# A change to a kernel

A Trainium2 kernel in raw Bass. Each change is traced through the code before it is run; then its result is given, and at the end why.

## The inputs

From the reference program:

~~~python
kernel_name = 'mk_vit_tower_cls_d1_tok_img768_r4_0d3323'
~~~

The reference program's inputs, by name, type and shape:

~~~text
x: float32 [16, 128, 128, 3]
cls_tok: float32 [1, 1, 192]
L0_tok_W: float32 [768, 192]
L0_tok_b: float32 [192]
L0_attn_w_qkv: float32 [192, 768]
L0_attn_temp: float32 [12, 1]
L0_attn_w_out: float32 [768, 192]
L0_attn_b_out: float32 [192]
L0_ffn_ln1_g: float32 [192]
L0_ffn_ln1_b: float32 [192]
L0_ffn_W1: float32 [768, 192]
L0_ffn_b1: float32 [768]
L0_ffn_ln2_g: float32 [768]
L0_ffn_ln2_b: float32 [768]
L0_ffn_W2: float32 [192, 768]
L0_ffn_b2: float32 [192]
L0_ffn_sparsity: float32 []
~~~

## The kernel

This version passes the check below. Parts that the changes do not touch are left out, as marked.

~~~python
from contextlib import ExitStack
import numpy as np
import concourse.bass as bass
from concourse import mybir
from concourse.alu_op_type import AluOpType as ALU
ACT = mybir.ActivationFunctionType
AX = mybir.AxisListType
F32 = mybir.dt.float32
BF16 = mybir.dt.bfloat16
I32 = mybir.dt.int32
F16 = mybir.dt.float16
U16 = mybir.dt.uint16
P = 128
# ... lines 14 to 16 left out
D = 192
HALF = D // 2
HID = 768
C = HID // P
HEADS = 12
IPT = P // PATCHES
TILES = BATCH // IPT
EPS = 1e-5
N_W = HID * D
WCOLS = N_W // P
HI_ROUNDS = 15
LO_ROUNDS = 16
ROUNDS = HI_ROUNDS + LO_ROUNDS
FOLD = SEQ // 2
BIG = 3.0e38
ROUND_MAGIC = 1.5 * 2.0 ** 23
# ... lines 33 to 41 stand in the diff
def head_row(h):
    c = h // 2
    return 32 * (c % 4) + 2 * (c // 4) + h % 2
def vit_block(nc, x_t, cls_tok, tok_w, rows3, w_qkv, temp_cols, w_out, ln1_gb, w1_flat, w1_t, b1,
              ln2_gb, w2_t, sparsity, head_cols, rows_ident, out):
    ctx = ExitStack()
    with ctx:
        def sb(name, shape, dt=F32):
            return ctx.enter_context(nc.sbuf_tensor(name, shape, dt))
        def pb(name, shape, dt=F32):
            return ctx.enter_context(nc.psum_tensor(name, shape, dt))
        def sem(name):
            return ctx.enter_context(nc.semaphore(name))
        x_sb = sb("x_sb", [P, TILES, C, P])
        tokw_sb = sb("tokw_sb", [P, C, D])
        rows3_sb = sb("rows3_sb", [P, 3, D])
        tokb_sb, bout_sb, b2_sb = (rows3_sb[:, i, :] for i in range(3))
        wqkv_sb = sb("wqkv_sb", [HALF, 2, HID])
        wout_sb = sb("wout_sb", [P, C, D])
# ... lines 61 to 68 left out
        ones = sb("ones", [P, P])
# ... lines 70 to 73 left out
        h0 = sb("h0", [P, TILES, D])
        h0c = sb("h0c", [BATCH, D])
        hn = sb("hn", [P, 2, D])
# ... lines 77 to 99 left out
        h1 = sb("h1", [P, TILES, D])
        h1c = sb("h1c", [BATCH, D])
        yn = sb("yn", [P, 2, D])
        ync = sb("ync", [BATCH, D])
# ... lines 104 to 107 left out
        w1q = sb("w1q", [HALF + 1, 2, HID])
        w1t_sb = sb("w1t_sb", [HALF, 2, HID])
# ... lines 110 to 117 stand in the diff
        crow = sb("crow", [P, D])
        gl = sb("gl", [P, 2, C, P + BATCH])
# ... lines 120 to 123 left out
        fin = sb("fin", [P, 2, D])
        w1f_sb = sb("w1f_sb", [P, WCOLS])
        w2f_sb = sb("w2f_sb", [P, C, D])
        w2f = w2f_sb[:, :, :].rearrange("p c n -> p (c n)")
        flat = [w1f_sb[:, :], w2f]
        absw = sb("absw", [P, 2, WCOLS])
        hi16 = sb("hi16", [P, 2, WCOLS], U16)
        lo16 = sb("lo16", [P, 2, WCOLS], U16)
        wide = sb("wide", [P, 2, WCOLS])
        cmask = sb("cmask", [P, 2, WCOLS], BF16)
        asum = sb("asum", [P, 2])
        part = sb("part", [P, 4], F16)
        signs = sb("signs", [P, WCOLS - ONES_COLS], BF16)
        cand_off = sb("cand_off", [P, 2])
        cand = sb("cand", [P, 2])
        turn = sb("turn", [P, 2])
        stepc = sb("stepc", [P, 1])
# ... lines 141 to 146 stand in the diff
        ps_w = pb("ps_w", [P, 2, 512])
        ps_b = pb("ps_b", [P, 2, 512])
        ps_l = pb("ps_l", [P, 512])
        ps_o = pb("ps_o", [P, 512])
        ps_t = pb("ps_t", [P, 512])
# ... lines 152 to 157 stand in the diff
        row_in = sem("row_in")
        flat_in = [sem("w1_flat_in"), sem("w2_flat_in")]
        q_in = sem("q_in")
        wqkv_in = sem("wqkv_in")
        attn_in = sem("attn_in")
        ffn_in = sem("ffn_in")
# ... lines 164 to 166 left out
        h0_ready = sem("h0_ready")
# ... lines 168 to 170 left out
        hn_turned = sem("hn_turned")
        hT_ready = sem("hT_ready")
# ... lines 173 to 216 left out
        abs_done = sem("abs_done")
        halves_ready = sem("halves_ready")
        q_step = sem("q_step")
        cand_ready = sem("cand_ready")
        mask_ready = sem("mask_ready")
        part_done = sem("part_done")
        part_copied = sem("part_copied")
# ... lines 224 to 237 stand in the diff
        rows_done = sem("rows_done")
        rows_ready = sem("rows_ready")
        N_ATTN = 3
        N_FFN = 4
        CLS = TILES
# ... lines 243 to 250 stand in the diff
            return t, CLS_WITH if t == CLS else t, col, n, h1c[:] if t == CLS else h1[:, t, :]
        def last_job(t):
# ... lines 253 to 255 left out
        def stores_before(i, j):
            return sum(1 if t == CLS else IPT for t, _, _ in JOBS[i:j:2])
        @block.sync
        def _(sp):
            sp.dma_start(x_sb[:, 0], x_t[0]).then_inc(x_in[0], 16)
            sp.dma_start(flat[0], w1_flat).then_inc(flat_in[0], 16)
            sp.dma_start(h0c[:], cls_tok.partition_broadcast(BATCH)).then_inc(row_in, 16)
            sp.dma_start(rows3_sb[:], rows3.partition_broadcast(P)).then_inc(row_in, 16)
# ... lines 264 to 268 left out
            sp.dma_start(w1t_sb[:], w1_t).then_inc(ffn_in, 16)
            sp.dma_start(w1q[HALF:HALF + 1, 1, :], b1).then_inc(ffn_in, 16)
            sp.dma_start(ln1gb_sb[:], ln1_gb).then_inc(ffn_in, 16)
            sp.dma_start(ln2gb_sb[:], ln2_gb).then_inc(ffn_in, 16)
            for i, (t, _, n) in enumerate(JOBS):
# ... lines 274 to 280 left out
            for i in range(2):
                sp.wait_ge(stored[i], 16 * stores_before(i, NJ))
# ... lines 283 to 289 stand in the diff
            return ps_w if j % 2 == 0 else ps_b
        def contract_bank(j):
            return ps_t if j % 2 == 0 else ps_o
# ... lines 293 to 295 left out
        def _(pe):
            def count(r, both=False):
                pe.wait_ge(mask_ready, r + 1)
                for m in range(2):
                    chunks = MCH if both or m == 0 else ONES_CH
                    for k in range(chunks):
                        last = nc.tensor.matmul(cnt_part[:, m:m + 1], cmask[:, m, k * P:(k + 1) * P],
                                                twos_bf[:, 0:1], start=(k == 0), stop=(k == chunks - 1))
                last.then_inc(part_done, 1)
            def total(r, both=False):
                pe.wait_ge(part_copied, r + 1)
                if not both:
                    nc.tensor.matmul(cnt_all, ones_bf[:], half_n[:], start=True, stop=False)
                    nc.tensor.matmul(cnt_all, ones_bf[:], part[:, 0:2], start=False, stop=False)
                    last = nc.tensor.matmul(cnt_all, ones_bf[:], part[:, 2:4], start=False, stop=True)
                else:
                    last = nc.tensor.matmul(cnt_all, ones_bf[:], part[:, 0:4:3], start=True, stop=True)
                last.then_inc(count_done, 1)
            def embed(t, ks):
# ... lines 315 to 322 stand in the diff
                    last = nc.tensor.matmul(dst, x_sb[:, t, k, :], tokw_sb[:, k, :],
                                            start=(k == 0), stop=(k == C - 1))
                if ks[-1] == C - 1:
                    last.then_inc(tok_done, 1)
            def turn_hn(f):
                n = BATCH if f == 0 else P
                pe.wait_ge(hn_ready, f + 1)
                if f >= 2:
                    pe.wait_ge(hT_ready, f - 1)
                for k in range(2):
                    last = nc.tensor.transpose(turn_bank(f)[0:HALF, k * P:k * P + n],
                                               hn[0:n, f % 2, k * HALF:(k + 1) * HALF], ident[0:n, 0:n])
                last.then_inc(hn_turned, 1)
            def project(t, cs):
                if cs[0] == 0:
                    pe.wait_ge(hT_ready, t + 2)
                    if t == 0:
                        pe.wait_ge(wqkv_in, 16)
                    else:
                        pe.wait_ge(w_copied, t)
                n = P + 1 if t == 0 else P
                at = t * P + (t > 0)
                for c in cs:
                    for k in range(2):
                        last = nc.tensor.matmul(ps_w[:, c // 3, (c % 3) * n:(c % 3 + 1) * n],
                                                wqkv_sb[:, k, c * P:(c + 1) * P], hT_all[:, k, at:at + n],
                                                start=(k == 0), stop=(k == 1))
                if cs[-1] == C - 1:
# ... lines 351 to 357 stand in the diff
                        j = 2 * (c % 3) + b
                        g = 32 * (c % 4)
                        last = nc.tensor.matmul(ps_l[g:g + 32, b * SEQ:(b + 1) * SEQ],
# ... lines 361 to 363 left out
            def spread(t, cs):
                if cs[0] == 0:
                    pe.wait_ge(pi_ready, t + 1)
                    if t == 0:
                        pe.wait_ge(h0_ready, TILES)
# ... lines 369 to 371 left out
                for c in cs:
                    last = nc.tensor.matmul(ps_b[:, c // 3, (c % 3) * 2 * (SEQ + 1):(c % 3 + 1) * 2 * (SEQ + 1)],
# ... lines 374 to 377 left out
            def combine(t, cs):
# ... lines 379 to 384 left out
                for c in cs:
                    last = nc.tensor.matmul(ps_o[:, 0:D], oT[:, t % 2, c, :], wout_sb[:, c, :],
# ... lines 387 to 389 left out
            def combine_cls():
                pe.wait_ge(ocls_ready, TILES)
                pe.wait_ge(h1_ready, TILES)
                for c in range(C):
                    last = nc.tensor.matmul(ps_o[0:BATCH, 0:D], ocls[:, c, :], wout_sb[:, c, :],
                                            start=(c == 0), stop=(c == C - 1))
                last.then_inc(out_done, 1)
            def beta_row():
                pe.wait_ge(tern_step, 4)
                pe.wait_ge(bet_ready, 1)
                for c in range(C):
                    nc.tensor.matmul(ps_t[:, 0:D], bet_b[:, c, :], w2q[:, c, :], start=(c == 0), stop=(c == C - 1))
            def column_sums():
                pe.wait_ge(w2g_ready, C)
                for c in range(C):
                    last = nc.tensor.matmul(ps_t[:, D:2 * D], ones[:], w2g[:, c, 0:D],
# ... lines 406 to 425 left out
            def hidden(t):
                n = width(t)
                pe.wait_ge(yT_ready, 2 * (t + 1))
                if t == 0:
                    pe.wait_ge(tern_step, 2)
# ... lines 431 to 441 left out
            def contract(i):
# ... lines 443 to 451 left out
                for c in range(C):
                    nc.tensor.matmul(dst[0:n, 0:D + 1], gl[:, ht % 2, c, at:at + n], w2g[:, c, :],
                                     start=(c == 0), stop=(c == C - 1))
                pe.wait_ge(gsum_ready, ht + 1)
                nc.tensor.matmul(dst[0:n, D + 1:D + 2], gsum[:, ht % 2, at:at + n], ones[:, 0:1],
                                 start=True, stop=True).then_inc(ffn_done, 1)
            pe.wait_ge(ones_set, 4)
# ... lines 459 to 507 stand in the diff
                if s >= 2:
                    combine(s - 2, range(2, 3))
# ... lines 510 to 527 stand in the diff
            combine(TILES - 2, range(C))
            turn_yn(1)
# ... lines 530 to 537 left out
            for t in range(1, TILES):
# ... lines 539 to 542 left out
                    contract(last_job(t) - 1)
                if t + 2 < TILES:
# ... lines 545 to 552 stand in the diff
            act.dma_start(hcols_sb[:], head_cols).then_inc(attn_in, 16)
            def signs_of(r):
                act.wait_ge(cand_ready, cands(r))
                if r == 0:
                    act.wait_ge(halves_ready, 2)
                keys = hi16 if r < HI_ROUNDS else lo16
                with nc.allow_low_precision(reason="whole numbers up to WCOLS are exact in float16"):
                    nc.scalar.activation(signs[:], keys[:, 1, ONES_COLS:], ACT.Sign, bias=cand[:, 1:2], scale=-1.0,
                                         accum_out=part[:, 1:2])
# ... lines 562 to 595 left out
            def exps(t):
                act.wait_ge(nmx_ready, t + 1)
                for b in range(IPT):
                    nc.scalar.activation(ex[:, b, :], ps_l[:, b * SEQ:(b + 1) * SEQ], ACT.Exp, bias=nmx[:, b:b + 1],
                                         accum_out=sm[:, b:b + 1]).then_inc(exp_done, 1)
            def scale_pi(t):
# ... lines 602 to 604 left out
                for b in range(IPT):
                    nc.scalar.activation(pi[:, b, 0:SEQ], ex[:, b, :], ACT.Copy, scale=rsm[:, b:b + 1],
                                         accum_out=sp[:, 0, b:b + 1]).then_inc(pi_scaled, 1)
# ... lines 608 to 619 left out
            def gamma_w2():
                act.wait_ge(gb_ready, 2)
                act.wait_ge(tern_step, 4)
                for c in range(C):
                    nc.scalar.activation(w2g[:, c, 0:D], w2q[:, c, :], ACT.Copy, scale=gb2_s[:, 0, c:c + 1])\
                        .then_inc(w2g_ready, 1)
            for r in range(EARLY):
                signs_of(r)
                copy_part(r)
            for t in range(TILES):
                r = EARLY + t
# ... lines 631 to 633 left out
                if t == PROJECT_0 + 1:
                    act.wait_ge(w_done, 1)
                    nc.scalar.copy(wcls[:], ps_w[:, :, 0:3 * (P + 1)].rearrange("p k (c n) -> p k c n", n=P + 1)
                                   [:, :, :, P]).then_inc(wcls_copied, 1)
# ... lines 638 to 671 stand in the diff
            gamma_w2()
# ... lines 673 to 675 left out
        def _(pool):
            def rstd_front(f):
# ... lines 678 to 682 left out
                nc.gpsimd.tensor_scalar(rs0[0:n, i, 0:1], mv0[0:n, i, 1:2], EPS, None, ALU.add).then_inc(rs0_step, 1)
# ... lines 684 to 686 left out
            def add_bias(f):
                pool.wait_ge(hn_ready, f + 1)
                if f == 0:
                    nc.gpsimd.tensor_tensor(h0c[:], h0c[:], bout_sb[0:BATCH, :], ALU.add).then_inc(bias_in_h0, 1)
                else:
                    nc.gpsimd.tensor_tensor(h0[:, f - 1, :], h0[:, f - 1, :], bout_sb, ALU.add)\
                        .then_inc(bias_in_h0, 1)
            def spread_cls():
                pool.wait_ge(wcls_copied, 1)
                for i in range(2):
                    for b in range(IPT):
# ... lines 698 to 700 left out
                        nc.gpsimd.tensor_tensor(
                            wsq[:, i, :, :, PATCHES].rearrange("p k (c b) -> p k c b", b=IPT)[:, :, :, b],
                            wcls[:], wcls[:], ALU.mult).then_inc(wcls_spread, 1)
            def dots(t):
# ... lines 705 to 707 left out
                nc.gpsimd.tensor_tensor(wwp[:], w_s[:, t % 2], wp[:, t % 2], ALU.mult).then_inc(wwp_ready, 1)
                pool.wait_ge(wwp_ready, t + 1)
                nc.gpsimd.tensor_tensor(wwp[:, :, :, 0:FOLD], wwp[:, :, :, 0:FOLD], wwp[:, :, :, SEQ - FOLD:SEQ],
                                        ALU.add).then_inc(wwp_folded, 1)
            def plus_one(t):
                pool.wait_ge(ds_ready, t + 1)
                pool.wait_ge(inv_sum_ready, t + 1)
                nc.gpsimd.tensor_tensor(att[:, 0, :], ds[:], inv_sum[:], ALU.mult).then_inc(att_step, 1)
                pool.wait_ge(att_step, 2 * t + 1)
                nc.gpsimd.tensor_scalar(att[:, 1, :], att[:, 0, :], -1.0, -1.0, ALU.mult, ALU.add)\
                    .then_inc(att_step, 1)
            def attend(t):
# ... lines 720 to 724 left out
                nc.gpsimd.tensor_tensor(dst, src[:, :, 0:PATCHES],
                                        att[:, 2, :].unsqueeze(2).to_broadcast([P, 12, PATCHES]), ALU.mult)\
                    .then_inc(oT_ready, 1)
                nc.gpsimd.tensor_tensor(ocls[:, :, IPT * t:IPT * (t + 1)],
                                        src[:, :, PATCHES].rearrange("p (c b) -> p c b", b=IPT),
                                        att[:, 2, :].rearrange("p (c b) -> p c b", b=IPT), ALU.mult)\
                    .then_inc(ocls_ready, 1)
            def rstd_mid(t):
                n = BATCH if t == CLS else P
                pool.wait_ge(st1_step, 2 * t + 2)
                nc.gpsimd.tensor_scalar(rs1[0:n, t, 0:1], mv1[0:n, t, 1:2], 1.0 + EPS, EPS * EPS, ALU.mult, ALU.add)\
# ... lines 736 to 739 left out
            def moments(i):
# ... lines 741 to 745 left out
                nc.gpsimd.tensor_tensor(ms[0:n, b, 0:1], mom[0:n, b, 0:1], mom[0:n, b, 0:1], ALU.mult)\
                    .then_inc(ms_step, 1)
                pool.wait_ge(ms_step, 5 * i + 1)
                nc.gpsimd.tensor_tensor(ms[0:n, b, 1:2], mom[0:n, b, 1:2], ms[0:n, b, 0:1], ALU.subtract)\
                    .then_inc(ms_step, 1)
                pool.wait_ge(ms_step, 5 * i + 2)
                nc.gpsimd.tensor_scalar(ms[0:n, b, 0:1], ms[0:n, b, 1:2], 0.0, EPS, ALU.max, ALU.add)\
# ... lines 753 to 757 left out
                nc.gpsimd.tensor_tensor(ms[0:n, b, 3:4], mom[0:n, b, 0:1], ms[0:n, b, 2:3], ALU.mult)\
                    .then_inc(ms_step, 1)
            def add_crow(i):
# ... lines 761 to 766 left out
                nc.gpsimd.tensor_tensor(h, h, crow[0:n, :], ALU.add).then_inc(crow_in_h1, 1)
            nc.gpsimd.memset(neg_half[:], -0.5).then_inc(memsets, 1)
            nc.gpsimd.memset(w2g[:, :, D:D + 1], 1.0).then_inc(memsets, 1)
# ... lines 770 to 772 left out
            add_bias(0)
# ... lines 774 to 779 stand in the diff
                if t >= 2:
                    rstd_mid(t - 2)
                dots(t)
                if t == LAST_ROUNDS:
# ... lines 784 to 795 left out
        def _(dve):
            nc.vector.memset(ones[:], 1.0).then_inc(ones_set, 1)
# ... lines 798 to 800 left out
            nc.vector.memset(half_n[:, 1:2], float(WCOLS - ONES_COLS)).then_inc(ones_set, 1)
# ... lines 802 to 806 left out
            def first_cands(rounds):
# ... lines 808 to 813 stand in the diff
                nc.vector.tensor_scalar(hi16[:, m, :], v[:, :, 1], 0x7FFF, None, ALU.bitwise_and)\
                    .then_inc(halves_ready, 1)
            def masks(r):
                dve.wait_ge(cand_ready, cands(r))
                keys = hi16 if r < HI_ROUNDS else lo16
                if r == 0:
                    dve.wait_ge(halves_ready, 2)
                nc.vector.tensor_scalar(cmask[:, 0, :], keys[:, 0, :], cand[:, 0:1], None, ALU.is_lt)
                nc.vector.tensor_scalar(cmask[:, 1, 0:ONES_COLS], keys[:, 1, 0:ONES_COLS], cand[:, 1:2], None,
                                        ALU.is_lt).then_inc(mask_ready, 1)
            def turn_of(r):
                dve.wait_ge(count_done, r + 1)
                nc.vector.tensor_scalar(turn[:], cnt_all, col(8), 0.5, ALU.is_le, ALU.subtract)\
                    .then_inc(turn_step, 1)
            def next_cand(r):
                dve.wait_ge(turn_step, r + 1)
                dve.wait_ge(step_halved, r + 1)
                nc.vector.scalar_tensor_tensor(cand[:], turn[:], stepc[:], cand[:], ALU.mult, ALU.add)\
                    .then_inc(cand_ready, 1)
            def halve(r):
                if r != HI_ROUNDS - 1:
                    nc.vector.tensor_scalar(stepc[:], stepc[:], 0.5, None, ALU.mult).then_inc(step_halved, 1)
# ... lines 836 to 854 stand in the diff
                if r == HI_ROUNDS - 1:
                    low_keys()
# ... lines 857 to 883 stand in the diff
                    dve.wait_ge(h0_ready, f)
# ... lines 885 to 889 left out
            def take_tok(t):
                dve.wait_ge(tok_done, t + 1)
                src = embed_bank(t)[:, 0:D]
                nc.vector.tensor_tensor(h0[:, t, :], src, tokb_sb, ALU.add).then_inc(h0_ready, 1)
            def norm_front(f):
                n = BATCH if f == 0 else P
                i = f % 2
                src = h0c[:] if f == 0 else h0[:, f - 1, :]
                dve.wait_ge(rs0_step, 2 * f + 2)
                if f >= 2:
                    dve.wait_ge(hn_turned, f - 1)
                nc.vector.tensor_scalar(hn[0:n, i, :], src, mv0[0:n, i, 0:1], rs0[0:n, i, 1:2],
                                        ALU.subtract, ALU.mult).then_inc(hn_ready, 1)
            def temp_cols_in():
                dve.wait_ge(attn_in, 16 * N_ATTN)
                nc.vector.tensor_tensor(tcols[:], hcols_sb[:], temp_sb[:], ALU.mult).then_inc(tcols_ready, 1)
            def norms(t):
                dve.wait_ge(wsq_ready, t + 1)
                if t == 0:
                    dve.wait_ge(wcls_spread, 4 * IPT)
                nc.vector.tensor_reduce(n2[:], wsq[:, t % 2].rearrange("p k j n -> p (k j) n"), AX.X, ALU.add)\
                    .then_inc(norm_step, 1)
            def guard_norms(t):
                dve.wait_ge(norm_step, 3 * t + 1)
                nc.vector.tensor_scalar(inv[:, 0, :], n2[:], 1e-24, None, ALU.max).then_inc(norm_step, 1)
            def invert_norms(t):
                dve.wait_ge(norm_step, 3 * t + 2)
                nc.vector.reciprocal(inv[:, 1, :], inv[:, 0, :]).then_inc(norm_step, 1)
            def place_norms(t):
                dve.wait_ge(norm_step, 3 * t + 3)
                if t == 0:
                    dve.wait_ge(tcols_ready, 1)
                if t >= 1:
                    dve.wait_ge(logits_done, t)
                nc.vector.tensor_tensor(invm[:, :, :].rearrange("p (c b) h -> p c b h", b=IPT),
                                        tcols[:, :, :].unsqueeze(2).to_broadcast([P, C, IPT, 32]),
                                        inv[:, 1, :].rearrange("p (c b) -> p c b", b=IPT).unsqueeze(3)
                                        .to_broadcast([P, C, IPT, 32]), ALU.mult).then_inc(invm_ready, 1)
            def row_max(t):
                dve.wait_ge(logits_done, t + 1)
                nc.vector.tensor_reduce(nmx[:], ps_l[:, 0:IPT * SEQ].rearrange("p (b n) -> p b n", n=SEQ),
# ... lines 931 to 934 left out
            def sum_guard(t):
                dve.wait_ge(pi_scaled, 2 * (t + 1))
                nc.vector.tensor_scalar(sp[:, 1, :], sp[:, 0, :], 1e-8, None, ALU.add).then_inc(sp_ready, 1)
# ... lines 938 to 940 left out
            def spread_view():
                return ps_b[:, :, 0:6 * (SEQ + 1)].rearrange("p k (j n) -> p k j n", n=SEQ + 1)
            def weigh(t):
# ... lines 944 to 947 left out
                nc.vector.tensor_tensor(wp[:, t % 2], w_s[:, t % 2], spread_view()[:, :, :, 0:SEQ], ALU.mult)\
# ... lines 949 to 953 left out
            def sum_dots(t):
# ... lines 955 to 957 left out
                nc.vector.tensor_reduce(ds[:], wwp[:, :, :, 0:SEQ - FOLD].rearrange("p k j n -> p (k j) n"),
                                        AX.X, ALU.add).then_inc(ds_ready, 1)
# ... lines 960 to 964 left out
            def take_out(t):
# ... lines 966 to 969 left out
                nc.vector.tensor_tensor(h1[:, t, :] if t < TILES else h1c[:], ps_o[0:n, 0:D], src, ALU.add)\
# ... lines 971 to 981 left out
            def sel_op(ins):
                done[0] += 1
                ins.then_inc(sel_step2, 1)
                dve.wait_ge(sel_step2, done[0])
            def lower_statistic():
                dve.wait_ge(cand_ready, ROUNDS + 2)
                sel_op(nc.vector.tensor_tensor(bits[:, 0, :], cand[:], cand_off[:], ALU.subtract))
                sel_op(nc.vector.tensor_copy(bits[:, 1, :], hi_f[:]))
                sel_op(nc.vector.tensor_scalar(bits[:, 2, :], bits[:, 1, :], 16, None, ALU.logical_shift_left))
                sel_op(nc.vector.tensor_tensor(bits[:, 3, :], bits[:, 2, :], bits[:, 0, :], ALU.bitwise_or))
                dve.wait_ge(abs_done, 2)
                for m in range(2):
                    last = nc.vector.tensor_scalar(cmask[:, m, :], absw[:, m, :], s_lo[:, m:m + 1], None, ALU.is_le)
                last.then_inc(mask_ready, 1)
            def next_statistic():
                for m in range(2):
                    sel_op(nc.vector.tensor_scalar(wide[:, m, :], absw[:, m, :], s_lo[:, m:m + 1], BIG,
                                                   ALU.is_le, ALU.mult))
                for m in range(2):
                    nc.vector.tensor_tensor_reduce(out=wide[:, m, :], in0=wide[:, m, :], in1=absw[:, m, :],
                                                   scale=1.0, scalar=BIG, op0=ALU.add, op1=ALU.min,
                                                   accum_out=sel[:, 0, m:m + 1]).then_inc(sel_step2, 1)
                    done[0] += 1
                dve.wait_ge(sel_step2, done[0])
                nc.vector.tensor_scalar(sel[:, 1, :], sel[:, 0, :], -1.0, None, ALU.mult).then_inc(next_ready, 1)
            def thresholds():
                dve.wait_ge(count_done, ROUNDS + 1)
                sel_op(nc.vector.tensor_scalar(sel[:, 5, :], cnt_all, 0.5, None, ALU.mult))
                nc.vector.tensor_scalar(sel[:, 3, :], sel[:, 5, :], col(5), None, ALU.is_gt).then_inc(sel_step, 1)
                dve.wait_ge(sel_step, 1)
                sel_op(nc.vector.tensor_tensor(sel[:, 4, :], sel[:, 3, :], s_lo, ALU.mult))
                sel_op(nc.vector.tensor_scalar(sel[:, 5, :], sel[:, 3, :], 1.0, None, ALU.subtract))
                dve.wait_ge(next_all, 1)
                sel_op(nc.vector.tensor_tensor(sel[:, 6, :], sel[:, 5, :], sel[:, 2, :], ALU.mult))
                sel_op(nc.vector.tensor_tensor(sel[:, 7, :], sel[:, 4, :], sel[:, 6, :], ALU.add))
                sel_op(nc.vector.tensor_scalar(sel[:, 8, :], s_lo, col(6), None, ALU.mult))
# ... lines 1018 to 1025 stand in the diff
                return sel[0:n, 11, m:m + 1]
            def ternary_1():
                dve.wait_ge(ffn_in, 16 * N_FFN)
                nc.vector.tensor_scalar(w1neg[:], w1t_sb[:], below(0, HALF), None, ALU.is_lt).then_inc(tern_step, 1)
                dve.wait_ge(tern_step, 1)
# ... lines 1031 to 1041 stand in the diff
            def spread_beta():
                dve.wait_ge(gb_ready, 2)
                nc.vector.tensor_copy(bet_b[:], gb2_s[:, 1, :].unsqueeze(2).to_broadcast([P, C, P]))\
                    .then_inc(bet_ready, 1)
            def common_rows():
                dve.wait_ge(rows_done, 1)
                nc.vector.tensor_tensor(crow[:], ps_t[:, 0:D], b2_sb, ALU.add).then_inc(rows_ready, 1)
                nc.vector.tensor_scalar(cg[:], ps_t[:, D:2 * D], -1.0, None, ALU.mult).then_inc(rows_ready, 1)
            def norm_mid(t):
# ... lines 1051 to 1054 left out
                nc.vector.tensor_scalar(dst, src, mv1[0:n, t, 0:1], rs1[0:n, t, 1:2], ALU.subtract, ALU.mult)\
                    .then_inc(ync_ready if t == CLS else yn_ready, 1)
            def take_yT(t):
# ... lines 1058 to 1061 left out
                for k in range(2):
                    nc.vector.tensor_scalar(yT[0:HALF, t % 2, k, 0:n],
                                            ffn_turn_bank(t)[0:HALF, 128 + k * n:128 + (k + 1) * n],
                                            gb1_s[:, 0, k:k + 1], gb1_s[:, 1, k:k + 1], ALU.mult, ALU.add)\
                        .then_inc(yT_ready, 1)
            def sum_squares(t):
# ... lines 1068 to 1071 left out
                nc.vector.tensor_reduce(gsum[:, t % 2, 0:n], glsq[:, t % 2, :, 0:n].rearrange("p c n -> p n c"),
                                        AX.X, ALU.add).then_inc(gsum_ready, 1)
            def take_moments(i):
# ... lines 1075 to 1078 left out
                nc.vector.tensor_scalar(mom[0:n, i % 2, :], contract_bank(i)[0:n, D:D + 2], 1.0 / HID, None, ALU.mult)\
                    .then_inc(mom_ready, 1)
            def finish(i):
# ... lines 1082 to 1087 left out
                nc.vector.scalar_tensor_tensor(fin[0:n, b, :], cg[0:n, :], ms[0:n, b, 3:4], h, ALU.mult, ALU.add)\
                    .then_inc(fin_step, 1)
# ... lines 1090 to 1146 stand in the diff
                    lower_statistic()
                if ahead:
# ... lines 1149 to 1165 stand in the diff
                    stats_mid(s - 2)
                    aggr_mid(s - 2)
# ... lines 1168 to 1180 stand in the diff
            sum_dots(TILES - 1)
            norm_mid(2)
# ... lines 1183 to 1205 left out
def kernel(x, cls_tok, L0_tok_W, L0_tok_b, L0_attn_w_qkv, L0_attn_temp, L0_attn_w_out, L0_attn_b_out, L0_ffn_ln1_g,
# ... lines 1207 to 1221 left out
    ins = {
        "x_t": img.transpose(2, 1, 0, 3),
        "cls_tok": np.asarray(cls_tok).reshape(D),
# ... lines 1225 to 1230 left out
        "w1_flat": np.asarray(L0_ffn_W1).reshape(P, WCOLS),
# ... lines 1232 to 1235 left out
        "sparsity": np.asarray(L0_ffn_sparsity).reshape(1),
# ... lines 1237 to 1241 left out
    for name, a in ins.items():
# ... lines 1243 to 1249 left out
~~~

## The check

Each version is built for the chip and then run in the instruction-level simulator with its race detector on. The run must end, and the outputs must be finite and agree with the reference within bounds. A version can fail by a data race, a semaphore race, a deadlock, NaN or inf, wrong values, a read of memory that it has not written, or a refusal by the build. The simulator fills memory that was never written with NaN and refuses most reads of bytes that still belong to an earlier tile.

## Change 1, to the kernel above

~~~diff
--- before.py
+++ after.py
@@ -33,9 +33,9 @@
 MCH = WCOLS // P
 ONES_CH = 4
 ONES_COLS = ONES_CH * P
-EARLY = 1
-ATTN_PLAN = [4, 4, 4, 4, 4, 2]
-assert EARLY + TILES + sum(ATTN_PLAN) == ROUNDS
+EARLY = 2
+ATTN_PLAN = [(0, 1, 2, 3), (0, 2, 3), (0, 1, 2, 3), (0, 1, 2, 3), (0, 1, 2, 3), (0, 1)]
+assert EARLY + TILES + sum(map(len, ATTN_PLAN)) == ROUNDS
 LAST_ROUNDS = len(ATTN_PLAN) - 1
 PROJECT_0 = 3
 CLS_WITH = 3
@@ -110,8 +110,9 @@
         w1neg = sb("w1neg", [HALF, 2, HID])
         gb1_s = sb("gb1_s", [HALF, 2, 2])
         gb2_s = sb("gb2_s", [P, 2, C])
-        w2q = sb("w2q", [P, C, D])
-        w2neg = sb("w2neg", [P, C, D])
+        w2_work = sb("w2_work", [P, 2, WCOLS])
+        hi_value = w2_work[:, :, :]
+        w2q, w2neg = (w2_work[:, i, :].rearrange("p (c n) -> p c n", n=D) for i in range(2))
         w2g = sb("w2g", [P, C, D + 1])
         bet_b = sb("bet_b", [P, C, P])
         cg = sb("cg", [P, D])
@@ -141,6 +142,7 @@
         q_sb = sb("q_sb", [P, 1])
         qs = sb("qs", [P, 12])
         hi_f = sb("hi_f", [P, 2])
+        hi_top = sb("hi_top", [P, 2])
         bits = sb("bits", [P, 4, 2], I32)
         sel = sb("sel", [P, 12, 2])
         w_scale = sb("w_scale", [P, 2])
@@ -152,6 +154,7 @@
         ps_c = pb("ps_c", [P, 512])
         cnt_part = ps_c[:, 0:2]
         cnt_all = ps_c[:, 4:6]
+        asum_all = ps_c[:, 8:10]
         x_in = [sem(f"x_in{t}") for t in range(TILES)]
         tokw_in = sem("tokw_in")
         consts_in = sem("consts_in")
@@ -224,14 +227,15 @@
         count_done = sem("count_done")
         turn_step = sem("turn_step")
         step_halved = sem("step_halved")
+        hi_value_ready = sem("hi_value_ready")
         low_step = sem("low_step")
         sel_step = sem("sel_step")
         sel_step2 = sem("sel_step2")
         next_ready = sem("next_ready")
         next_all = sem("next_all")
-        asum_done = sem("asum_done")
         thresh_ready = sem("thresh_ready")
         tern_step = sem("tern_step")
+        scale_ready = sem("scale_ready")
         gb_ready = sem("gb_ready")
         w2g_ready = sem("w2g_ready")
         bet_ready = sem("bet_ready")
@@ -243,8 +247,9 @@
         JOBS = [(t, 0, P) for t in range(TILES)]
         JOBS.insert(CLS_WITH + 1, (CLS, P, BATCH))
         NJ = len(JOBS)
-        rounds_of = {s: [EARLY + TILES + sum(ATTN_PLAN[:s]) + i for i in range(k)]
-                     for s, k in enumerate(ATTN_PLAN)}
+        starts = [EARLY + TILES + sum(map(len, ATTN_PLAN[:i])) for i in range(len(ATTN_PLAN))]
+        rounds_of = {i: {place: starts[i] + k for k, place in enumerate(places)}
+                     for i, places in enumerate(ATTN_PLAN)}
         block = ctx.enter_context(nc.Block())
         def job(i):
             t, col, n = JOBS[i]
@@ -283,7 +288,7 @@
         def turn_bank(f):
             return ps_t if f % 2 == 0 else ps_b[:, 0, :]
         def embed_bank(t):
-            return ps_o if t % 2 == 0 else ps_b[:, 1, :]
+            return (ps_o, ps_b[:, 1, :], ps_l)[t % 3]
         def ffn_turn_bank(j):
             return ps_c if j % 2 == 0 else ps_l
         def hidden_bank(j):
@@ -315,8 +320,8 @@
                 if ks[0] == 0:
                     if t == 0:
                         pe.wait_ge(tokw_in, 16)
-                    if t >= 2:
-                        pe.wait_ge(h0_ready, t - 1)
+                    if t >= 3:
+                        pe.wait_ge(h0_ready, t - 2)
                     pe.wait_ge(x_in[t], 16)
                 dst = embed_bank(t)[:, 0:D]
                 for k in ks:
@@ -351,7 +356,9 @@
                     last.then_inc(w_done, 1)
             def logits(t):
                 pe.wait_ge(invm_ready, t + 1)
-                if t >= 1:
+                if t == 0:
+                    pe.wait_ge(h0_ready, TILES - 2)
+                else:
                     pe.wait_ge(exp_done, 2 * t)
                 for b in range(IPT):
                     for c in range(C):
@@ -459,49 +466,46 @@
             embed(0, range(C))
             for r in range(EARLY):
                 count(r)
-                embed(1, range(0, 3))
+                embed(1, range(3 * r, 3 * r + 3))
                 total(r)
             pe.wait_ge(consts_in, 16)
             for t in range(TILES):
-                r = EARLY + t
-                if t + 1 < TILES:
-                    embed(t + 1, range(3 if t == 0 else 0, 4))
-                if t == PROJECT_0:
-                    project(0, range(0, 3))
-                count(r)
+                if t + 2 < TILES:
+                    embed(t + 2, range(C))
+                if t == PROJECT_0 or t == TILES - 2:
+                    project(0 if t == PROJECT_0 else 1, range(0, 3))
+                count(EARLY + t)
                 turn_hn(t)
-                if t + 1 < TILES:
-                    embed(t + 1, range(4, C))
                 if t == PROJECT_0:
                     project(0, range(3, C))
-                total(r)
-                if t == TILES - 1:
+                total(EARLY + t)
+                if t == TILES - 2:
                     logits(0)
             turn_hn(TILES)
+            turn_hn(TILES)
             for s in range(TILES):
-                rr = rounds_of.get(s, [])
+                rr = rounds_of.get(s, {})
                 ahead = s + 1 < TILES
-                if ahead:
+                if 1 <= s < TILES - 1:
                     project(s + 1, range(0, 3))
-                if s == LAST_ROUNDS + 1:
-                    pe.wait_ge(abs_done, 2)
-                    pe.wait_ge(sel_step, 1)
-                    nc.tensor.matmul(cnt_all, ones[:], asum[:], start=True, stop=True).then_inc(asum_done, 1)
-                if len(rr) > 0:
+                if 0 in rr:
                     count(rr[0])
                 if ahead:
                     project(s + 1, range(3, 4))
-                if len(rr) > 0:
+                if s == 1:
+                    pe.wait_ge(abs_done, 2)
+                    nc.tensor.matmul(asum_all, ones[:], asum[:], start=True, stop=True)
+                if 0 in rr:
                     total(rr[0])
                 if ahead:
                     project(s + 1, range(4, C))
                 if s >= 2:
                     combine(s - 2, range(0, 1))
-                if len(rr) > 1:
+                if 1 in rr:
                     count(rr[1])
                 if s >= 2:
                     combine(s - 2, range(1, 2))
-                if len(rr) > 1:
+                if 1 in rr:
                     total(rr[1])
                 if s == LAST_ROUNDS:
                     count(ROUNDS, both=True)
@@ -510,18 +514,18 @@
                 if s == LAST_ROUNDS:
                     total(ROUNDS, both=True)
                 spread(s, range(0, 4))
-                if len(rr) > 2:
+                if 2 in rr:
                     count(rr[2])
                 spread(s, range(4, C))
-                if len(rr) > 2:
+                if 2 in rr:
                     total(rr[2])
                 if s >= 2:
                     combine(s - 2, range(3, C))
-                if len(rr) > 3:
+                if 3 in rr:
                     count(rr[3])
                 if ahead:
                     logits(s + 1)
-                if len(rr) > 3:
+                if 3 in rr:
                     total(rr[3])
             turn_yn(0)
             hidden(0)
@@ -545,8 +549,8 @@
                     hidden(t + 2)
         @block.scalar
         def _(act):
+            act.dma_start(q_sb[:], sparsity.partition_broadcast(P)).then_inc(q_in, 16)
             act.dma_start(tokw_sb[:], tok_w).then_inc(tokw_in, 16)
-            act.dma_start(q_sb[:], sparsity.partition_broadcast(P)).then_inc(q_in, 16)
             act.dma_start(w2f_sb[:], w2_t).then_inc(flat_in[1], 16)
             act.dma_start(ri_sb[:], rows_ident).then_inc(consts_in, 16)
             act.dma_start(temp_sb[:], temp_cols.partition_broadcast(P)).then_inc(attn_in, 16)
@@ -638,34 +642,34 @@
                     square_w(0)
                 if t == PROJECT_0 + 2:
                     copy_w(0)
+                if t in (2, 3):
+                    m = t - 2
+                    nc.scalar.activation(absw[:, m, :], flat[m], ACT.Abs, accum_out=asum[:, m:m + 1])\
+                        .then_inc(abs_done, 1)
             for s in range(TILES):
-                rr = rounds_of.get(s, [])
+                rr = rounds_of.get(s, {})
                 ahead = s + 1 < TILES
-                if len(rr) > 0:
+                if 0 in rr:
                     signs_of(rr[0])
                 if s == 0:
                     copy_hT(TILES)
                 exps(s)
-                if len(rr) > 0:
+                if 0 in rr:
                     copy_part(rr[0])
                 scale_pi(s)
-                if len(rr) > 1:
+                if 1 in rr:
                     signs_of(rr[1])
                     copy_part(rr[1])
                 if ahead:
                     square_w(s + 1)
                 if s == LAST_ROUNDS:
                     copy_part(ROUNDS)
-                if len(rr) > 2:
+                if 2 in rr:
                     signs_of(rr[2])
                     copy_part(rr[2])
                 if ahead:
                     copy_w(s + 1)
-                if s == 0:
-                    for m in range(2):
-                        nc.scalar.activation(absw[:, m, :], flat[m], ACT.Abs, accum_out=asum[:, m:m + 1])\
-                            .then_inc(abs_done, 1)
-                if len(rr) > 3:
+                if 3 in rr:
                     signs_of(rr[3])
                     copy_part(rr[3])
             gelu(0)
@@ -774,6 +778,10 @@
             for t in range(TILES):
                 rstd_front(t + 1)
                 add_bias(t + 1)
+                if t in (1, 2):
+                    pool.wait_ge(halves_ready, 2)
+                    nc.gpsimd.tensor_scalar(hi_value[:, t - 1, :], hi16[:, t - 1, :], 65536.0, None, ALU.mult)\
+                        .then_inc(hi_value_ready, 1)
                 if t == PROJECT_0 + 1:
                     spread_cls()
             for t in range(TILES):
@@ -808,6 +816,26 @@
                 nc.vector.memset(cand[:, 0:1], 2.0 ** (rounds - 1))
                 nc.vector.memset(cand[:, 1:2], 2.0 ** (rounds - 1) - 0.5).then_inc(cand_ready, 1)
             first_cands(HI_ROUNDS)
+            dve.wait_ge(q_in, 16)
+            steps = [0]
+            def q_op(ins):
+                steps[0] += 1
+                ins.then_inc(q_step, 1)
+                dve.wait_ge(q_step, steps[0])
+            def col(i):
+                return qs[:, i:i + 1]
+            q_op(nc.vector.tensor_scalar(col(0), q_sb[:], float(N_W - 1), None, ALU.mult))
+            q_op(nc.vector.tensor_scalar(col(1), col(0), ROUND_MAGIC, None, ALU.add))
+            q_op(nc.vector.tensor_scalar(col(1), col(1), ROUND_MAGIC, None, ALU.subtract))
+            q_op(nc.vector.tensor_tensor(col(2), col(1), col(0), ALU.is_gt))
+            q_op(nc.vector.tensor_tensor(col(2), col(1), col(2), ALU.subtract))
+            q_op(nc.vector.tensor_scalar(col(4), col(2), 0.0, float(N_W - 1), ALU.max, ALU.min))
+            q_op(nc.vector.tensor_scalar(col(8), col(4), 2.0, None, ALU.mult))
+            q_op(nc.vector.tensor_tensor(col(3), col(0), col(2), ALU.subtract))
+            q_op(nc.vector.tensor_scalar(col(6), col(3), -1.0, 1.0, ALU.mult, ALU.add))
+            q_op(nc.vector.tensor_scalar(col(7), col(3), 0.0, None, ALU.is_gt))
+            q_op(nc.vector.tensor_tensor(col(7), col(2), col(7), ALU.add))
+            q_op(nc.vector.tensor_scalar(col(5), col(7), 0.0, float(N_W - 1), ALU.max, ALU.min))
             for m in range(2):
                 dve.wait_ge(flat_in[m], 16)
                 v = flat[m].bitcast(U16).rearrange("p (n e) -> p n e", e=2)
@@ -836,19 +864,19 @@
             def low_keys():
                 nc.vector.tensor_tensor(hi_f[:], cand[:], cand_off[:], ALU.subtract).then_inc(low_step, 1)
                 dve.wait_ge(low_step, 1)
-                for m in range(2):
-                    nc.vector.tensor_scalar(wide[:, m, :], hi16[:, m, :], hi_f[:, m:m + 1], 65536.0,
-                                            ALU.subtract, ALU.mult).then_inc(low_step, 1)
+                nc.vector.tensor_scalar(hi_top[:], hi_f[:], 65536.0, None, ALU.mult).then_inc(low_step, 1)
+                dve.wait_ge(low_step, 2)
+                dve.wait_ge(hi_value_ready, 2)
                 for m in range(2):
                     v = flat[m].bitcast(U16).rearrange("p (n e) -> p n e", e=2)
-                    dve.wait_ge(low_step, 2 + m)
-                    nc.vector.tensor_tensor(wide[:, m, :], wide[:, m, :], v[:, :, 0], ALU.add).then_inc(low_step, 1)
+                    nc.vector.scalar_tensor_tensor(wide[:, m, :], hi_value[:, m, :], hi_top[:, m:m + 1], v[:, :, 0],
+                                                   ALU.subtract, ALU.add).then_inc(low_step, 1)
                 for m in range(2):
-                    dve.wait_ge(low_step, 4 + m)
+                    dve.wait_ge(low_step, 3 + m)
                     nc.vector.tensor_scalar(lo16[:, m, :], wide[:, m, :], 0.0, 65535.0, ALU.max, ALU.min)\
                         .then_inc(low_step, 1)
                 nc.vector.memset(stepc[:], 2.0 ** (LO_ROUNDS - 1)).then_inc(step_halved, 1)
-                dve.wait_ge(low_step, 7)
+                dve.wait_ge(low_step, 6)
                 first_cands(LO_ROUNDS)
             def next_masks(r):
                 dve.wait_ge(cand_ready, cands(r) + 1)
@@ -857,27 +885,6 @@
                 if r + 1 < ROUNDS:
                     masks(r + 1)
                 halve(r)
-            masks(0)
-            dve.wait_ge(q_in, 16)
-            steps = [0]
-            def q_op(ins):
-                steps[0] += 1
-                ins.then_inc(q_step, 1)
-                dve.wait_ge(q_step, steps[0])
-            def col(i):
-                return qs[:, i:i + 1]
-            q_op(nc.vector.tensor_scalar(col(0), q_sb[:], float(N_W - 1), None, ALU.mult))
-            q_op(nc.vector.tensor_scalar(col(1), col(0), ROUND_MAGIC, None, ALU.add))
-            q_op(nc.vector.tensor_scalar(col(1), col(1), ROUND_MAGIC, None, ALU.subtract))
-            q_op(nc.vector.tensor_tensor(col(2), col(1), col(0), ALU.is_gt))
-            q_op(nc.vector.tensor_tensor(col(2), col(1), col(2), ALU.subtract))
-            q_op(nc.vector.tensor_scalar(col(4), col(2), 0.0, float(N_W - 1), ALU.max, ALU.min))
-            q_op(nc.vector.tensor_scalar(col(8), col(4), 2.0, None, ALU.mult))
-            q_op(nc.vector.tensor_tensor(col(3), col(0), col(2), ALU.subtract))
-            q_op(nc.vector.tensor_scalar(col(6), col(3), -1.0, 1.0, ALU.mult, ALU.add))
-            q_op(nc.vector.tensor_scalar(col(7), col(3), 0.0, None, ALU.is_gt))
-            q_op(nc.vector.tensor_tensor(col(7), col(2), col(7), ALU.add))
-            q_op(nc.vector.tensor_scalar(col(5), col(7), 0.0, float(N_W - 1), ALU.max, ALU.min))
             def stats_front(f):
                 n = BATCH if f == 0 else P
                 if f >= 1:
@@ -1018,8 +1025,6 @@
                 sel_op(nc.vector.tensor_scalar(sel[:, 9, :], sel[:, 7, :], col(3), None, ALU.mult))
                 sel_op(nc.vector.tensor_tensor(sel[:, 10, :], sel[:, 8, :], sel[:, 9, :], ALU.add))
                 sel_op(nc.vector.tensor_scalar(sel[:, 11, :], sel[:, 10, :], -1.0, None, ALU.mult))
-                dve.wait_ge(asum_done, 1)
-                sel_op(nc.vector.tensor_scalar(w_scale[:], cnt_all, 1.0 / N_W, None, ALU.mult))
             def above(m, n=P):
                 return sel[0:n, 10, m:m + 1]
             def below(m, n=P):
@@ -1031,11 +1036,13 @@
                 nc.vector.scalar_tensor_tensor(w1q[0:HALF], w1t_sb[:], above(0, HALF), w1neg[:],
                                                ALU.is_gt, ALU.subtract).then_inc(tern_step, 1)
             def ternary_2():
-                nc.vector.tensor_scalar(w2neg[:], w2f_sb[:], below(1), None, ALU.is_lt).then_inc(tern_step, 1)
+                nc.vector.tensor_scalar(w2neg, w2f_sb[:], below(1), None, ALU.is_lt).then_inc(tern_step, 1)
                 dve.wait_ge(tern_step, 3)
-                nc.vector.scalar_tensor_tensor(w2q[:], w2f_sb[:], above(1), w2neg[:],
+                nc.vector.scalar_tensor_tensor(w2q, w2f_sb[:], above(1), w2neg,
                                                ALU.is_gt, ALU.subtract).then_inc(tern_step, 1)
             def scale_gb():
+                dve.wait_ge(scale_ready, 1)
+                dve.wait_ge(ffn_in, 16 * N_FFN)
                 nc.vector.tensor_scalar(gb1_s[:], ln1gb_sb[:], w_scale[0:HALF, 0:1], None, ALU.mult)\
                     .then_inc(gb_ready, 1)
                 nc.vector.tensor_scalar(gb2_s[:], ln2gb_sb[:], w_scale[:, 1:2], None, ALU.mult).then_inc(gb_ready, 1)
@@ -1090,57 +1097,59 @@
                 dve.wait_ge(fin_step, 2 * i + 1)
                 nc.vector.scalar_tensor_tensor(fin[0:n, b, :], contract_bank(i)[0:n, 0:D], ms[0:n, b, 2:3],
                                                fin[0:n, b, :], ALU.mult, ALU.add).then_inc(fin_step, 1)
+            masks(0)
             dve.wait_ge(row_in, 32)
             stats_front(0)
             aggr_front(0)
             for r in range(EARLY):
                 turn_of(r)
-                norm_front(0)
                 next_cand(r)
                 next_masks(r)
+                if r == 0:
+                    norm_front(0)
             for t in range(TILES):
                 take_tok(t)
+                if t == PROJECT_0 + 3:
+                    norms(0)
                 turn_of(EARLY + t)
                 stats_front(t + 1)
+                if t == PROJECT_0 + 3:
+                    guard_norms(0)
                 next_cand(EARLY + t)
+                if t == PROJECT_0 + 3:
+                    invert_norms(0)
+                    place_norms(0)
                 aggr_front(t + 1)
                 next_masks(EARLY + t)
                 norm_front(t + 1)
                 if t == PROJECT_0 + 1:
                     temp_cols_in()
-                if t == PROJECT_0 + 2:
-                    norms(0)
-                    guard_norms(0)
-                if t == PROJECT_0 + 3:
-                    invert_norms(0)
-                    place_norms(0)
             for s in range(TILES):
-                rr = rounds_of.get(s, [])
-                before = rounds_of.get(s - 1, [])
+                rr = rounds_of.get(s, {})
+                before = rounds_of.get(s - 1, {})
                 ahead = s + 1 < TILES
-                if len(before) > 3:
+                if 3 in before:
                     turn_of(before[3])
                     next_cand(before[3])
                 row_max(s)
-                if len(before) > 3:
+                if 3 in before:
                     next_masks(before[3])
                 soft_scale(s)
-                if s == LAST_ROUNDS + 1:
-                    thresholds()
-                    ternary_1()
-                if len(rr) > 0:
+                if 0 in rr:
                     turn_of(rr[0])
+                if s == 1:
+                    nc.vector.tensor_scalar(w_scale[:], asum_all, 1.0 / N_W, None, ALU.mult).then_inc(scale_ready, 1)
                 sum_guard(s)
-                if len(rr) > 0:
+                if 0 in rr:
                     next_cand(rr[0])
                 invert_sum(s)
-                if len(rr) > 0:
+                if 0 in rr:
                     next_masks(rr[0])
-                if len(rr) > 1:
+                if 1 in rr:
                     turn_of(rr[1])
                 if s >= 1:
                     sum_dots(s - 1)
-                if len(rr) > 1:
+                if 1 in rr:
                     next_cand(rr[1])
                     next_masks(rr[1])
                 if s == LAST_ROUNDS:
@@ -1149,17 +1158,19 @@
                     norms(s + 1)
                 if s >= 1:
                     invert_att(s - 1)
-                if len(rr) > 2:
+                if 2 in rr:
                     turn_of(rr[2])
                 if ahead:
                     guard_norms(s + 1)
-                if len(rr) > 2:
+                if 2 in rr:
                     next_cand(rr[2])
                 if ahead:
                     invert_norms(s + 1)
                     place_norms(s + 1)
-                if len(rr) > 2:
+                if 2 in rr:
                     next_masks(rr[2])
+                if s == LAST_ROUNDS + 1:
+                    thresholds()
                 weigh(s)
                 if s >= 2:
                     take_out(s - 2)
@@ -1168,13 +1179,14 @@
                 if s == LAST_ROUNDS:
                     next_statistic()
                 if s == LAST_ROUNDS + 1:
+                    ternary_1()
                     scale_gb()
-                    ternary_2()
                     norm_mid(0)
-            spread_beta()
             take_yT(0)
             norm_mid(1)
             take_yT(1)
+            ternary_2()
+            spread_beta()
             take_out(TILES - 2)
             stats_mid(TILES - 2)
             aggr_mid(TILES - 2)
~~~

### Trace

1. The hunks, in order.
   - Constants: `EARLY` 1→2, and `ATTN_PLAN` becomes tuples of places.
   - `w2_work` replaces `w2q` and `w2neg`, and also holds `hi_value`. `hi_top` is new.
   - `asum_all = ps_c[:, 8:10]`. `hi_value_ready` and `scale_ready` are added, `asum_done` goes.
   - `rounds_of` maps place to round.
   - `embed_bank` rotates `ps_o`, `ps_b[:,1]`, `ps_l`, and the `h0_ready` wait moves to distance 3.
   - `logits(0)` gains a wait on `h0_ready`.
   - The PE front loop is reordered: `project(1, 0..3)` and `logits(0)` come at t = TILES-2, and `turn_hn(TILES)` now stands twice.
   - The `asum` matmul moves to s == 1, between `count` and `total`.
   - ACT: the `q_in` DMA goes first, and `absw` is computed at t = 2 and 3.
   - Pool: writes `hi_value`.
   - DVE: the q ops move earlier, `low_keys` is rewritten, `w_scale` is computed at s == 1, and `thresholds`, `ternary_1` and `ternary_2` move.

2. Round arithmetic. The old assertion is 1 + TILES + 22 = 31, so TILES = 8. The new one is 2 + 8 + (4+3+4+4+4+2 = 21) = 31, so it holds. `starts` is [10, 14, 17, 21, 25, 29]. For s = 1 the map is {0:14, 2:15, 3:16}. Engines guard with `in rr` and `in before`, and all 31 rounds are issued once.

3. Are the embed banks safe? Tile 3 reuses `ps_o` after `h0_ready` ≥ 1 (`take_tok(0)`). Tile 7 waits `h0_ready` ≥ 5, so tile 4, the previous user of `ps_b[:,1]`, has been taken. `ps_l` holds tiles 2 and 5, and `logits(0)` waits `h0_ready` ≥ 6, which is `take_tok(5)`. `embed(1)` is split 0..2 and 3..5 over r = 0, 1 with nothing else in its bank. This closes.

4. Does the front hang? PE at t = 6 reaches `logits(0)`, waiting `invm_ready` ≥ 1. DVE issues `place_norms(0)` at t = 6 after `next_cand(8)`, needing `count_done` 9. PE gives that in `total(8)`, before `logits(0)`. `norms(0)` needs `wcls_spread`, produced by Pool at t = 4 after ACT copies `wcls`, whose `w_done` comes from `project(0)` at t = 3. `project(1, 0..3)` at t = 6 waits `hT_ready` ≥ 3 and `w_copied` ≥ 1, with `copy_w(0)` at ACT t = 5. No cycle is visible.

5. `hi_value`: Pool writes slice m at t = 1, 2 after `halves_ready` ≥ 2, and DVE reads both after `hi_value_ready` ≥ 2 in round 14. All operands are in SBUF, which Pool may access. The later writers of `w2_work`, in `ternary_2`, are on DVE and follow `wide`'s completion through the `low_step` waits. The arithmetic hi·65536 − hi_top + low has the same integer result as the old form, apart from fp32 rounding far outside the clamp; 15 bits times 65536 is exact. `low_step` counts are 1, 2, 3-4, 5-6, matching `wait_ge(low_step, 6)`. This holds.

6. The doubled transpose. After the front loop the text is `turn_hn(TILES)` and again `turn_hn(TILES)`. With f = 8: n = 128, `wait_ge(hn_ready, 9)`, `wait_ge(hT_ready, 7)`, bank `ps_t` since 8 is even, then `hn_turned` += 1. The first call raises `hn_turned` from 8 to 9. For the second call both waits are already met by the first, so PE proceeds straight to rewriting `ps_t[0:HALF, 0:256]` and raises `hn_turned` to 10.

7. Who reads `ps_t` then? ACT runs `copy_hT(TILES)` at s = 0, after `signs_of(rr[0])`. Its body is left out; `hn_turned` counts one increment per f, so its natural threshold is 9, reached by the first call. Could anything else order the second write before the copy? `signs_of(10)` waits `cand_ready`, which depends on `count_done` for round 9, that is `total(9)` on PE at t = 7, before either turn. Could the second write wait for the copy? Its `hT_ready` wait is 7, while this copy would be the ninth. So neither direction is ordered: PE writes `ps_t` while ACT may read the same bytes. The rewritten data are identical, but the access is still unordered, and the Trainium skill's PSUM page says a TensorE write and a ScalarE read in one bank and quadrant are a collision, not arbitrated.

8. Does the extra `hn_turned` mislead another printed wait? `norm_front` waits f − 1, at most 7, so no.

9. The moved `asum` matmul. At s = 1 PE runs `count(14)`, which ends in `last.then_inc(part_done, 1)`; then `project(2, 3..4)`; then waits `abs_done` ≥ 2, met since ACT's t = 3; then `matmul(asum_all, ...)` into `ps_c`; and only then `total(14)` with `wait_ge(part_copied, 15)`. ACT's `copy_part(14)` carries `cnt_part` out of `ps_c` after `part_done`. Is the matmul ordered after that copy? The `part_copied` wait comes after it, so no. This is a second unordered pairing by bank (columns 8:10 against 0:2). `start=True` clears bits, not data, and the count groups are closed.

10. The `w_scale` read follows `turn_of(14)`, so `count_done` orders it after the `asum` matmul. The next count waits for `masks(15)`, issued later on DVE. `scale_gb` waits `scale_ready`, and `gamma_w2` still waits `tern_step` ≥ 4 and `gb_ready` ≥ 2. `ternary_2` follows `take_yT(1)` on DVE; `turn_yn(1)` and `hidden(0)` need only `tern_step` 2 from `ternary_1`. These close on the printed lines.

11. Weighing. The arithmetic, slots and wait counts of the rearrangement hold. Two PSUM accesses are unordered: the second `turn_hn(8)` write to `ps_t` against `copy_hT(8)`, on the same bytes and met first, and the `asum` matmul against `copy_part(14)` in bank `ps_c`. The forecast is a data race reported on `ps_t`; the omitted body of `copy_hT` is the only reservation there.

Verdict before the run: it fails with a data race (chance of passing: 4 in 100).

### Result

The version failed with a data race.

~~~text
PsumBankConflict: PSUM bank conflict (core 0): Activation READ(ps_t) and the earlier PE WRITE(ps_t) both use PSUM bank 6, partitions 0-31, and nothing orders them: the earlier instruction is PE instruction #258 and engine Activation is only synchronized with PE instructions through #256.
Prior Instruction I-416 :  PE Matmult out=[dt.float32@ps_t_set+128:[[512, 96], [1, 128]]] in=[dt.float32@ri_sb_set+768:[[896, 128], [1, 128]], dt.float32@hn_set+96:[[384, 128], [1, 96]]] start_tensor_calc=True stop_tensor_calc=True is_transpose=True tile_size=(128, 128) tile_position=(0, 0)  update:S[hn_turned]++1
Current Instruction I-1473 : ACT TensorCopy wait:S[hn_turned]>=9 out=[dt.float32@hT_all_set+897:[[2050, 96], [1025, 2], [1, 128]]] in=[dt.float32@ps_t_set:[[512, 96], [1, 256]]]  update:S[hT_ready]++1
~~~

## Trying a fix

Steps 6 and 7 found it: PE #258 is the last transpose of the second `turn_hn(TILES)`, and ACT's `hn_turned` >= 9 covers PE only through #256. One call must go. Step 9's `asum_all` write against `copy_part(14)` in `ps_c` is the same slip and needs `part_copied` >= 15 first.

~~~diff
--- before.py
+++ after.py
@@ -483,5 +483,4 @@
                     logits(0)
             turn_hn(TILES)
-            turn_hn(TILES)
             for s in range(TILES):
                 rr = rounds_of.get(s, {})
@@ -495,4 +494,5 @@
                 if s == 1:
                     pe.wait_ge(abs_done, 2)
+                    pe.wait_ge(part_copied, rr[0] + 1)
                     nc.tensor.matmul(asum_all, ones[:], asum[:], start=True, stop=True)
                 if 0 in rr:
~~~

With one call, `hn_turned` ends at 9 and the copy's wait covers every transpose into `ps_t`. The new wait is the one `total(14)` makes next, so it adds no cycle: ACT's `copy_part(14)` needs only `count(14)`, already issued, and earlier work. `turn_of(14)` still orders the `w_scale` read. The remaining risk is a later unordered pair hidden by the first stop, in left-out lines around the moved `thresholds` and `ternary_2`. Chance of passing: 87 in 100.

The patched version passed the check.

The pass confirms the patch as a whole: the `ps_t` conflict is gone and no other fault showed. The patched version was not run on a chip. Deleting the repeated call cures the reported fault and loses no work. The `part_copied` wait was not tested alone, and the need for it rests on the left-out body of `copy_part`, as does the forecast's account of what that copy needs. It gives up only overlap of the `asum_all` matmul with that copy.

## Why change 1 failed

The deciding rule is the message's: a PE write and an ACT read of one PSUM bank and quadrant must be ordered, even when the data are equal. Before the change a single `turn_hn(TILES)` stood there, so the copy's threshold covered the last write. The `asum` matmul then stood at s = `LAST_ROUNDS + 1`, where no count round was open and no copy out of `ps_c` for one was pending.

A chip could be harmed (not run): the Trainium skill's PSUM page says a TensorE write overlapping a ScalarE read in one bank and quadrant raises `PSUM_COLLISION`, with mostly wrong data read.

The trace in hindsight. Steps 6 and 7 decided it, with the right cause. Step 7 inferred the copy's threshold from the count of `hn_turned`, the body of `copy_hT` being left out; the message confirms 9. Step 9's second fault, the `asum` matmul against `copy_part(14)` in `ps_c`, is not named by the message and rests on the left-out body of `copy_part`, so it stays likely. In the patched version the matmul waits for `part_copied` ≥ 15, so that pair is ordered. Steps 3, 4 and 5, and step 10 apart from the wait now put before the `asum` matmul, concern lines the repair leaves alone, and the passing run shows the simulator accepts them; part of steps 4 and 10 rested on left-out bodies such as `turn_yn`.

To carry over. When a rearranged PE program repeats a call that writes a PSUM bank, check whether its waits are already met by the first call and whether the reader's semaphore threshold covers the last write. Also check which copies out of a shared bank come between a moved matmul and its neighbours.
